# A change to a kernel

A Trainium2 kernel in raw Bass. Each change is traced through the code before it is run; then its result is given, and at the end why.

## The inputs

From the reference program:

~~~python
kernel_name = 'mk_seq_postln_d2_jaxref_r8_804cb2'
~~~

The reference program's inputs, by name, type and shape:

~~~text
L0_attn_x: float32 [2, 1024, 256]
L0_attn_w_qkv: float32 [256, 768]
L0_attn_w_out: float32 [256, 256]
L0_attn_b_out: float32 [256]
L0_ffn_W_up: float32 [1024, 256]
L0_ffn_W_gate: float32 [1024, 256]
L0_ffn_W_down: float32 [256, 1024]
L1_attn_Wq: float32 [256, 256]
L1_attn_Wkv: float32 [256, 128]
L1_attn_Wo: float32 [256, 256]
L1_attn_bo: float32 [256]
L1_ffn_w_gate: float32 [1024, 256]
L1_ffn_w_up: float32 [1024, 256]
L1_ffn_w_down: float32 [256, 1024]
~~~

## The kernel

This version passes the check below. Parts that the changes do not touch are left out, as marked.

~~~python
from contextlib import ExitStack
import numpy as np
import concourse.bass as bass
from concourse import mybir
ALU = mybir.AluOpType
ACT = mybir.ActivationFunctionType
AX = mybir.AxisListType
F32 = mybir.dt.float32
F32R = mybir.dt.float32r
BF16 = mybir.dt.bfloat16
I32 = mybir.dt.int32
P = 128
B, T, D = 2, 1024, 256
TOK = B * T
NT = TOK // P
TB = T // P
KD = D // P
H, HD = 16, 16
HG = 4
NG = H // HG
N = B * NG
E = 1024
KE = E // P
CH = 512
NC = TOK // CH
RING = 4
CT = CH // P
WIN, GLOB = 32, 64
PARTS = 3
Q_PART = (0, 0, 0, 1, 1, 2)
K_PART = (0, 1, 2, 0, 1, 0)
NPAIR = len(Q_PART)
# ... lines 33 to 36 left out
QUANT_EPS = 1e-8
# ... lines 38 to 46 left out
        self.index = index
        self.dot_rows = NPAIR * HD
        self.score_rows = self.dot_rows + (0 if index == 0 else NPOS)
        self.rows = self.score_rows + 2
# ... lines 51 to 64 left out
    lo, hi = half * CH, (half + 1) * CH
# ... lines 66 to 69 left out
def selected(layer, half, kt):
    lo, hi = columns_of(layer, half, kt)
    if layer.index == 0:
        return (kt * P, kt * P + P) if lo <= kt * P < hi else None
    j0 = key_tile(layer, kt)[0]
    a, b = max(lo, j0 - WIN), min(hi, j0 + P + WIN)
    return (a, b) if a < b else None
def plan(layer, group):
# ... lines 78 to 83 left out
    late, last = group >= 1, group == N - 1
    steps, given, given_next = [], 0, 0
    tail = [("values", nq - 1), ("evict", 1), ("norm", 1)]
    for n, (half, kt) in enumerate(quads):
# ... lines 88 to 107 left out
        if n >= 1:
            steps.append(("values", n - 1, 0))
            if quads[n - 1][0] != half:
                steps.append(("evict", quads[n - 1][0], 0))
        if n >= 2 and quads[n - 2][0] != quads[n - 1][0]:
# ... lines 113 to 120 stand in the diff
    return steps
def opening_of(layer, proj):
# ... lines 123 to 144 stand in the diff
        out.append(step)
        if step[0] == "values" and step[2] == 0:
# ... lines 147 to 153 stand in the diff
        self.nc, self.K, self.L, self.dram, self.i = nc, K, L, dram, i
        self.x_loaded = [sem(f"x_loaded{c}") for c in range(NC)] if i == 0 else None
        self.ident_loaded = sem("ident_loaded") if i == 0 else None
        self.w_loaded = sem("wqkv_loaded" + tag)
        self.ffn_loaded = sem("ffn_loaded0") if i == 0 else None
        self.xt_full = sem("xt_full" + tag)
        self.xt_act = sem("xt_act" + tag)
        self.xt_dve = sem("xt_dve" + tag)
        self.proj_full = sem("proj_full" + tag)
# ... lines 163 to 173 stand in the diff
        self.abs_sum = sem("abs_sum") if i == 0 else None
        self.total = sem("abs_total") if i == 0 else None
        self.tern = sem("ternary_step") if i == 0 else None
        self.width = NW = 3 * D if i == 0 else D + 2 * L.kv_width
        self.xt = prob[:].rearrange("p q h c -> p (q h c)").rearrange("p (k t) -> p k t", k=KD)
        self.part = [buf[:, BUFS - 1, :, :].rearrange("p h t -> p (h t)")[:, j * PARTS * CH:(j + 1) * PARTS * CH]
                     .rearrange("p (k c) -> p k c", k=PARTS) for buf in (K.qop, K.kop) for j in range(RING // 2)]
        self.rest = K.staging[:].rearrange("p (r c) -> p r c", r=RING)
        if i == 0:
            self.w = sb(stack, "wqkv", [P, KD, NW], F32)
# ... lines 184 to 190 stand in the diff
            self.xct, self.xc, self.vt, self.w = (t[:] for t in before_weights)
            self.cw = sb(stack, "cw", [P, 4, NT], F32)
            self.units = [(b, m, c) for b in range(B) for m in (KD, 0, 1) for c in range(2)]
            self.v_units = list(range(B))
        self.turns = [(c, s, k) for c in range(NC) for s in range(1 + i) for k in range(KD)]
# ... lines 196 to 198 left out
    def rows_of(self, m):
        return P if self.i == 0 or self.is_q(m) else self.L.kv_width
# ... lines 201 to 204 left out
    def steps(self, b):
        half, turned = len(self.units) // 2, len(self.turns) // 2
        units = [("unit", u) for u in range(b * half, (b + 1) * half)]
        turns = [("turn", n) for n in range(b * turned, (b + 1) * turned)]
        if self.i == 0:
# ... lines 210 to 226 stand in the diff
            pe.wait_ge(self.rest1, k + 1)
# ... lines 228 to 241 stand in the diff
        if i == 0 or self.is_q(m):
            g0 = b * NG + (m % KD) * (NG // KD)
            dst = (self.dram.q_parts if self.is_q(m) else self.dram.k_parts)[i][:, g0:g0 + NG // KD]
            dst = dst.rearrange("k g d (h t) -> (g d h) k t", t=T)[:, :, cols]
            sp.dma_start(dst, part[u % RING][0:r, :, :]).then_inc(self.sent[u % RING], 16)
        else:
            dst = self.dram.k_parts[i][:, b * NG:(b + 1) * NG].rearrange("k g d t -> (g d) k t")[:, :, cols]
            sp.dma_start(dst, part[u % RING][0:r, :, :]).then_inc(self.sent[u % RING], 16)
    def wait_sent(self, sp, u):
        for k in range(RING):
            sp.wait_ge(self.sent[k], 16 * self.sent_before(u, k))
# ... lines 253 to 264 stand in the diff
                               ).then_inc(self.xt_act, 1)
        elif what == "v":
            act.wait_ge(self.v_full, k + 1)
            src = ps[:, self.bank("v", k), :]
            if self.i == 0:
                b, c = self.v_units[k]
                for j in range(2):
                    nc.scalar.copy(self.K.v_all[:, b * NG:(b + 1) * NG, 2 * c + j, :],
                                   src[:, j * D:(j + 1) * D].rearrange("p (g d) -> p g d", g=NG)
                                   ).then_inc(self.v_done, 1)
# ... lines 275 to 277 left out
        elif what == "unit":
            b, m, c = self.units[k]
            r = self.rows_of(m)
            src = ps[:, self.bank("unit", k), :]
            act.wait_ge(self.proj_full, k + 1)
            if k >= RING:
                act.wait_ge(self.sent[k % RING], 16 * self.sent_before(k, k % RING))
            nc.scalar.activation(self.part[k % RING][0:r, 0, :], src[0:r, :], ACT.Copy,
                                 scale=0.25 if self.is_q(m) else 1.0).then_inc(self.part1, 1)
            if self.i == 1 and not self.is_q(m):
                nc.scalar.copy(self.vt[r:P, b, c * CH:(c + 1) * CH], src[r:P, :]).then_inc(self.vt_done, 1)
                if c == 0:
                    nc.scalar.copy(self.vt[r:P, b, T:T + GLOB], src[r:P, 0:GLOB]).then_inc(self.vt_done, 1)
            if k >= 1:
# ... lines 292 to 297 stand in the diff
        self.nc.scalar.copy(self.part[u % RING][0:r, 1, :], self.rest[0:r, u % RING, :]).then_inc(self.part2, 1)
    def third_part(self, dve, u):
# ... lines 300 to 329 stand in the diff
                                      ).then_inc(self.xt_dve, 1)
        elif what == "unit":
            b, m, c = self.units[k]
# ... lines 333 to 365 stand in the diff
        nc, K, ps, i, w = self.nc, self.K, self.K.ps, self.i, self.w
        if what in ("turn", "unit", "v"):
            self.freed(pe, (what, k))
        if what == "turn":
            c, s, half = self.turns[k]
            if i == 0 and half == 0:
                if c == 0:
                    pe.wait_ge(self.ident_loaded, 16)
                pe.wait_ge(self.x_loaded[c], 16)
# ... lines 375 to 381 stand in the diff
            bank = self.bank(what, k)
            if i == 0:
                b, c = self.v_units[k]
                for j in range(2):
                    t0 = b * T + (2 * c + j) * P
                    for half in range(KD):
                        last = nc.tensor.matmul(ps[:, bank, j * D:(j + 1) * D], self.xt[:, half, t0:t0 + P],
                                                w[:, half, 2 * D:3 * D], start=(half == 0), stop=(half == KD - 1))
            else:
                r = self.L.kv_width
                pe.wait_ge(self.vt_done, 3 * (k + 1))
                for t in range(TB):
                    j0 = GLOB + t * P
                    last = nc.tensor.transpose(ps[:, bank, t * HG * HD:(t + 1) * HG * HD],
                                               self.vt[r:P, k, j0:j0 + P], K.ident[r:P, r:P])
            last.then_inc(self.v_full, 1)
        elif what == "unit":
# ... lines 399 to 406 stand in the diff
                last = nc.tensor.matmul(ps[:, self.bank(what, k), :], w[:, half, m * P:(m + 1) * P],
                                        src[:, half, t0:t0 + CH], start=(half == 0), stop=(half == KD - 1))
            last.then_inc(self.proj_full, 1)
# ... lines 410 to 416 stand in the diff
        self.K, self.L, self.dram = K, L, dram
        self.loaded = [sem(f"operands_loaded{tag}{k}") for k in range(BUFS)]
        self.const_rows = [sem(f"constant_rows{tag}{k}") for k in range(2)]
        self.sent = [sem(f"parts_sent{tag}{k}") for k in range(RING)]
        self.loads = 2 * NPAIR + L.index
        self.consts = 1 + L.index
    def constants(self, sp, buf):
        L, kop, kpos = self.L, self.K.kop, self.dram.kpos
        sp.dma_start(kop[L.score_rows:L.rows, buf, :, :],
                     kpos[NPOS - 2:NPOS, 1:2, :].to_broadcast((2, L.key_sets, T))).then_inc(self.const_rows[buf // (BUFS - 1)], 16)
        if L.index == 1:
            sp.dma_start(kop[L.dot_rows:L.score_rows, buf, :, :], kpos).then_inc(self.const_rows[buf // (BUFS - 1)], 16)
# ... lines 429 to 435 stand in the diff
            sp.dma_start(kop[rows, buf, :, :],
                         k.rearrange("d (h t) -> d h t", t=T) if L.index == 0
                         else k.unsqueeze(1).to_broadcast((HD, L.key_sets, T))).then_inc(self.loaded[buf], 16)
        if L.index == 1:
            sp.dma_start(qop[L.dot_rows:L.score_rows, buf, :, :], self.dram.qpos[n]).then_inc(self.loaded[buf], 16)
def attend(nc, sem, sb, K, L, dram, prep):
    i = L.index
    tag = str(i)
    ps, attn, ident, identb, tri, keep = K.ps, K.attn, K.ident, K.identb, K.tri, K.keep
    RD, RS, RA = L.dot_rows, L.score_rows, L.rows
    quads = quads_of(L)
    units = units_of(L)
    NU, NX, NQ = len(units), HG * len(quads), len(quads)
    NM = HG * TB
    last_quad = [max(q for q in range(NQ) if quads[q][0] == half) for half in range(2)]
# ... lines 451 to 457 stand in the diff
    MH = HG if i == 0 else HG // 2
    v_staged = sem("v_staged" + tag)
    residual = prep.residual
    s_full = sem("s_full" + tag)
    max_done = sem("max_done" + tag)
# ... lines 463 to 471 left out
    t_full = sem("t_full" + tag)
    exp_done = sem("exp_done" + tag)
# ... lines 474 to 479 left out
    with ExitStack() as st:
# ... lines 481 to 485 left out
        prob = sb(st, "prob" + tag, [P, 2, HG, CH], F32)
        wf = K.staging
        mpart = sb(st, "mpart" + tag, [P, 2, P // 2], BF16)
        mrow = sb(st, "mrow" + tag, [P, P], BF16)
        ot = sb(st, "ot" + tag, [P, CH], F32)
# ... lines 491 to 496 stand in the diff
        block = st.enter_context(nc.Block())
        @block.sync
        def _(sp):
            def load_table(g):
                sp.dma_start(table[:, g % TABLES, :], dram.table[g % H]).then_inc(table_loaded[g % TABLES], 16)
            def send_rows(n):
                sp.wait_ge(m_copied, n + 1)
# ... lines 504 to 535 left out
            for j in range(3 if i == 1 else 0):
                if j >= 1:
                    sp.wait_ge(w_cut, 4 * j)
                wt = dram.ffn[1][j].rearrange("(k p) n -> p k n", p=P)
                sp.dma_start(wf[:].rearrange("p (k n) -> p k n", k=wt.shape[1]), wt).then_inc(w_loaded, 16)
            for n in range(N - 1):
                if 1 <= n <= N - BUFS:
                    sp.wait_ge(values_done, n * NQ)
                    operands.load(sp, n - 1 + BUFS)
                send_rows(n + 1)
        @block.gpsimd
        def _(pool):
# ... lines 548 to 558 stand in the diff
                for j in range(2):
                    pool.dma_start(K.bias[:, j, :], dram.bias[j].to_broadcast((P, D))).then_inc(K.tri_loaded, 16)
# ... lines 561 to 577 left out
            def step(group, steps):
                for what, k, later in steps:
                    n = group + later
                    if what == "exp" and k % MH == MH - 1 and diagonal[k // HG] is not None:
                        pool.wait_ge(exp_done, n * NX + (k + 1))
                        half, kt = quads[k // HG]
                        a, b = diagonal[k // HG]
                        j0, rows = key_tile(L, kt)
                        cells = prob[0:rows, k // HG % 2, k % HG + 1 - MH:k % HG + 1, a - half * CH:b - half * CH]
                        if i == 0:
                            nc.gpsimd.affine_select(out=cells, in_=cells, pattern=[[0, HG], [1, P]],
                                                    compare_op=ALU.is_ge, fill=zero, base=0, channel_multiplier=-1
                                                    ).then_inc(masked, 1)
                        else:
                            off = a - (j0 - WIN)
                            bits = cells.bitcast(I32)
                            nc.gpsimd.tensor_tensor(bits, bits, keep[0:rows, off:off + b - a].unsqueeze(1)
                                                    .to_broadcast((rows, MH, b - a)), ALU.mult
                                                    ).then_inc(masked, 1)
                    elif what == "stage":
                        if group >= 1:
                            pool.wait_ge(values_done, group * NQ)
                        if n == NG:
                            pool.wait_ge(proj.v_done, (2 - i) * len(proj.v_units))
                        stage(n, n % BUFS)
                    elif what == "cut":
                        j, cols = k // 2, slice(k % 2 * E, (k % 2 + 1) * E)
                        pool.wait_ge(w_loaded, 16 * (j + 1))
                        nc.gpsimd.tensor_copy(K.wffn[:, j, 0, cols], wf[:, cols]).then_inc(w_cut, 1)
                        pool.wait_ge(w_cut, 2 * k + 1)
                        nc.gpsimd.tensor_tensor(K.wffn[:, j, 1, cols], wf[:, cols],
# ... lines 609 to 616 stand in the diff
            for t in range(NT):
                nc.gpsimd.tensor_tensor(K.x[:, t, :], K.x[:, t, :], K.bias[:, i, :], ALU.add).then_inc(residual, 1)
            pool.wait_ge(residual, NT)
            all_groups(step)
        @block.vector
        def _(dve):
            def step(group, steps):
                for what, k, later in steps:
                    n = group + later
                    if what == "max":
                        h, qt, lo, hi = units[k]
# ... lines 628 to 640 left out
                        nc.vector.tensor_tensor_reduce(out=sums[k % 2][:, lo:hi], in0=scores, in1=mask, scale=1.0,
                                                       scalar=LOWEST, op0=ALU.add, op1=ALU.max,
                                                       accum_out=maxes[:, h, qt:qt + 1]).then_inc(max_done, 1)
# ... lines 644 to 659 left out
                    elif what == "norm":
# ... lines 661 to 663 left out
                        side = ps[:, SIDE, :].rearrange("p (a d) -> p a d", d=2 * HD)
# ... lines 665 to 679 left out
        def _(act):
            def step(group, steps):
                for what, k, later in steps:
                    n = group + later
                    if what == "exp":
                        half, kt = quads[k // HG]
                        lo, hi = columns_of(L, half, kt)
                        rows = key_tile(L, kt)[1]
                        q = k // HG
                        if k % HG == 0 and n * NQ + q >= 2:
# ... lines 690 to 696 stand in the diff
                        if k == 1:
                            act.wait_ge(o_turned, n * 2 + 1)
                        nc.scalar.copy(ot[:], ps[:, O_BANK, :]).then_inc(evicted, 1)
                    elif what in Projection.STEPS:
                        proj.act(act, what, k)
                    elif what in Preparation.STEPS:
                        prep.act(act, what, k)
            if i == 0:
                act.dma_start(proj.w[:], dram.wq[0].rearrange("(k p) n -> p k n", p=P)).then_inc(proj.w_loaded, 16)
            else:
                act.dma_start(proj.w[:, :, 0:D], dram.wq[1].rearrange("(k p) n -> p k n", p=P)
                              ).then_inc(proj.w_loaded, 16)
                act.dma_start(proj.w[:, :, D:proj.width], dram.wkv.rearrange("(k p) n -> p k n", p=P)
                              ).then_inc(proj.w_loaded, 16)
# ... lines 711 to 713 left out
        def _(pe):
            def score(k, par):
                h, qt, lo, hi = units[k]
                i0 = qt * P
                for a, b in cut(lo, hi):
                    last = nc.tensor.matmul(ps[:, S_BANK + 2 * (k % S_SLOTS) + a // CH, a % CH:a % CH + b - a],
# ... lines 720 to 733 stand in the diff
                start = True
                for v, a, b in ((1, 0, j0 + WIN), (2, j0 + WIN, j0 + 3 * WIN), (0, j0 + 3 * WIN, T)):
                    a, b = max(a, lo), min(b, hi)
                    if a < b:
                        last = mm(a, b, kop[0:RA, par, v, j0:j0 + rows], q[:, a:b], start)
                        start = False
                return last
            def values(qd, par):
                half, kt = quads[qd]
                lo, hi = columns_of(L, half, kt)
                vt_ = kt if key_tile(L, kt)[1] == P else TB
                opening = qd == 0 or quads[qd - 1][0] != half
# ... lines 746 to 751 left out
                for h in range(HG):
                    last = nc.tensor.matmul(ps[32 * h:32 * h + 32, O_BANK, lo % CH:lo % CH + hi - lo],
# ... lines 754 to 756 left out
                return last
            def step(group, steps):
                for what, k, later in steps:
                    n = group + later
                    b = n % BUFS
# ... lines 762 to 769 stand in the diff
                            pe.wait_ge(loaded[b], (n // BUFS + 1) * (16 * operands.loads))
                        if n * NU + k >= S_SLOTS:
                            pe.wait_ge(max_done, n * NU + (k + 1 - S_SLOTS))
                        score(k, b).then_inc(s_full, 1)
                    elif what == "rows":
# ... lines 775 to 777 left out
                        nc.tensor.transpose(ps[:, SIDE, :].bitcast(BF16)[:, 0:P],
                                            mpart[:].rearrange("p k u -> p (k u)"), identb[:]).then_inc(m_turned, 1)
                    elif what == "exp":
                        if n == 0 and k == 0:
                            proj.wait_all_read(pe)
# ... lines 783 to 791 stand in the diff
                            pe.wait_ge(evicted, n * 2 + 1)
                        elif k == 0 and n >= 1:
                            pe.wait_ge(evicted, n * 2)
                        pe.wait_ge(exp_done, n * NX + HG * (k + 1))
                        if diagonal[k] is not None:
                            pe.wait_ge(masked, HG // MH * (n * upto[-1] + upto[k]))
                        values(k, b).then_inc(values_done, 1)
                    elif what == "norm":
# ... lines 800 to 806 left out
                        for j in range(CT):
                            last = nc.tensor.transpose(ps[:, SIDE, j * P:(j + 1) * P], ot[:, j * P:(j + 1) * P],
# ... lines 809 to 816 left out
class Preparation:
    STEPS = ("gather", "turn_attn", "copy_attn", "project", "add", "inverse", "normalise", "turn_x", "high", "low")
    def __init__(self, nc, sem, sb, stack, K, L):
        tag = str(L.index)
        self.nc, self.K = nc, K
# ... lines 822 to 827 left out
        self.y_full = sem("y_full" + tag)
        self.n_full = sem("n_full" + tag)
        self.n_hi = sem("n_hi" + tag)
        self.n_lo = sem("n_lo" + tag)
        self.gate_full = sem("gate_full" + tag)
        self.added = [sem(f"added{tag}{s}") for s in range(2)]
# ... lines 834 to 839 left out
        self.wo = sb(stack, "wo" + tag, [P, KD, D], F32)
        self.ag = K.staging[:, 0:CT * D].rearrange("p (t d) -> p t d", t=CT)
# ... lines 842 to 848 stand in the diff
            t0 = CT * c % TB
            g0 = (CT * c // TB) * NG
# ... lines 851 to 885 left out
    def normalise(self, dve, c, second):
# ... lines 887 to 892 left out
    def inverse(self, pool, c, second):
# ... lines 894 to 901 left out
    def act(self, act, what, c):
        nc = self.nc
        if what == "high":
            if c >= 2:
                act.wait_ge(self.gate_full, KE * (c - 1))
            for k in range(KD):
                act.wait_ge(self.n_full, c * KD + k + 1)
                nc.scalar.copy(self.xs[:, c % 2, 0, k, :], self.bank(c, k)).then_inc(self.n_hi, 1)
    def pe(self, pe, what, c):
# ... lines 911 to 916 stand in the diff
                for j in range(CT):
                    last = nc.tensor.transpose(self.bank(c, k)[:, j * P:(j + 1) * P], self.ag[:, j, k * P:(k + 1) * P],
# ... lines 919 to 936 stand in the diff
                                               K.x[:, CT * c + j, k * P:(k + 1) * P], K.ident[:])
                last.then_inc(self.n_full, 1)
def feed_forward(nc, sem, sb, K, L, dram, prep):
    i = L.index
    tag = str(i)
    ps, x = K.ps, K.x
    last_layer = i == 1
    up_full = sem("up_full" + tag)
    gate_full = prep.gate_full
    silu_done = sem("silu_done" + tag)
    hid = sem("hid" + tag)
    h_hi = sem("h_hi" + tag)
    h_lo = sem("h_lo" + tag)
# ... lines 950 to 958 stand in the diff
        sg = sb(st, "sg" + tag, [P, 2, CH], F32)
        hf = sb(st, "hf" + tag, [P, 2, CH], F32)
        w = K.wffn
# ... lines 962 to 1075 left out
def build(nc, dram):
    layers = (Layer(0), Layer(1))
    dram.q_parts = [nc.dram_tensor(f"q_parts{i}", (PARTS, N, HD, HG * T), BF16, kind="Internal").ap()
                    for i in range(2)]
    dram.k_parts = [nc.dram_tensor(f"k_parts{i}", (PARTS, N, HD, (HG, 1)[i] * T), BF16, kind="Internal").ap()
                    for i in range(2)]
    with ExitStack() as top:
        def sb(stack, name, shape, dt):
            return stack.enter_context(nc.sbuf_tensor(name, shape, dt))
        def sem(name):
            return top.enter_context(nc.semaphore(name))
        K = Chip()
        K.ps = top.enter_context(nc.psum_tensor("ps", [P, 8, CH], F32))
        K.x = sb(top, "x", [P, NT, D], F32)
        K.ident = sb(top, "ident", [P, P], F32)
        K.identb = sb(top, "identb", [P, P], BF16)
        K.tri = sb(top, "tri", [P, T], BF16)
        K.keep = sb(top, "keep", [P, P + 2 * WIN], I32)
        K.tri_loaded = sem("const_loaded")
        K.ones = sb(top, "ones", [P, P], F32)
        K.power = sb(top, "power", [P, CT], F32)
        K.scales = sb(top, "scales", [P, 3], F32)
        K.bias = sb(top, "bias", [P, 2, D], F32)
        for L in layers:
            with ExitStack() as layer:
                with ExitStack() as early:
# ... lines 1102 to 1108 stand in the diff
                K.attn = sb(layer, f"attn{L.index}", [P, N, TB, HG * HD], F32)
                K.staging = sb(layer, f"staging{L.index}", [P, KD * E], F32)
                prep = Preparation(nc, sem, sb, layer, K, L)
                with ExitStack() as values:
# ... lines 1113 to 1115 left out
                    K.operands = Operands(nc, sem, K, L, dram)
                    attend(nc, sem, sb, K, L, dram, prep)
                feed_forward(nc, sem, sb, K, L, dram, prep)
# ... lines 1119 to 1121 left out
def three_parts(a):
    parts = []
# ... lines 1124 to 1128 left out
def constants():
# ... lines 1130 to 1134 left out
    high, low, unit = (pos // P * P).astype(np.float32), (pos % P).astype(np.float32), np.ones(T, np.float32)
# ... lines 1136 to 1175 left out
    dram = Dram()
    dram.x, dram.out = t["x"], out
    dram.ident, dram.identb, dram.tri, dram.keep = t["ident"], t["identb"], t["tri"], t["keep"]
    dram.kpos, dram.qpos, dram.table = t["kpos"], t["qpos"], t["table"]
    dram.wq, dram.wkv = (t["w_qkv0"], t["w_q1"]), t["w_kv1"]
    dram.wo, dram.bias = (t["w_out0"], t["w_out1"]), (t["b_out0"], t["b_out1"])
    dram.ffn = ((t["up0"], t["gate0"], t["down0"]), (t["gate1"], t["up1"], t["down1"]))
# ... lines 1183 to 1185 left out
~~~

## The check

Each version is built for the chip and then run in the instruction-level simulator with its race detector on. The run must end, and the outputs must be finite and agree with the reference within bounds. A version can fail by a data race, a semaphore race, a deadlock, NaN or inf, wrong values, a read of memory that it has not written, or a refusal by the build. The simulator fills memory that was never written with NaN and refuses most reads of bytes that still belong to an earlier tile.

## Change 1, to the kernel above

~~~diff
--- before.py
+++ after.py
@@ -113,8 +113,8 @@
             steps.append(("norm", quads[n - 2][0], 0))
         if n == rows_at and stream:
             steps.append(("rows", 0, 1))
-        if last and layer.index == 0 and n < 3:
-            steps.append(("ternary", n, 0))
+        if layer.index == 0 and 1 <= group <= 3 and selected(layer, half, kt) is None:
+            steps.append(("ternary", 4 * (group - 1) + kt, 0))
     if last:
         steps += [(what, k, 0) for what, k in tail]
         steps = with_preparation(steps, nq)
@@ -123,22 +123,25 @@
     first = proj.steps(0)
     behind = proj.steps(1) + [("flush", 0)]
     maxima = [("max", u, 1) for u in range(len(units_of(layer)))]
+    end = []
     if layer.index == 0:
-        at = first.index(("unit", 6))
-        first[at:at] = [("abs", j) for j in range(3)] + [("total", 0), ("threshold", 0)]
+        behind += [("abs", j) for j in range(3)]
+        end = [("total", 0, 0), ("threshold", 0, 0)]
     out = [(what, k, 0) for what, k in first]
     for n, unit in enumerate(maxima):
         out.append(unit)
         upto = [-(-len(behind) * m // (len(maxima) - 2)) for m in (n, n + 1)]
         out += [(what, k, 0) for what, k in behind[upto[0]:upto[1]]]
-    return out + [("parts", 0, 1), ("rows", 0, 1)]
+    return out + end + [("parts", 0, 1), ("rows", 0, 1)]
 def with_preparation(steps, nq):
     at = {2: [("gather", 0), ("turn_attn", 0), ("copy_attn", 0), ("gather", 1)],
-          4: [("project", 0), ("add", 0), ("turn_attn", 1), ("copy_attn", 1)],
-          5: [("inverse", 0)],
-          6: [("project", 1), ("add", 1), ("normalise", 0)],
-          7: [("inverse", 1)],
-          8: [("turn_x", 0), ("high", 0), ("low", 0), ("normalise", 1)],
+          3: [("project", 0)],
+          4: [("project", 1), ("add", 0)],
+          5: [("inverse", 0), ("turn_attn", 1), ("copy_attn", 1)],
+          6: [("project", 2), ("normalise", 0)],
+          7: [("project", 3), ("add", 1)],
+          8: [("inverse", 1)],
+          9: [("turn_x", 0), ("high", 0), ("low", 0), ("normalise", 1)],
           10: [("turn_x", 1), ("high", 1), ("low", 1)]}
     out = []
     for step in steps:
@@ -147,7 +150,7 @@
             out += [(what, c, 0) for what, c in at.get(step[1], ())]
     return out
 class Projection:
-    BANKS = (4, 5, 6)
+    BANKS, SIDE = (4, 5, 6), 7
     STEPS = ("weigh", "divide", "scale", "turn", "unit", "flush", "v", "abs", "total", "threshold", "ternary")
     def __init__(self, nc, sem, sb, stack, K, L, dram, prep, prob, before_weights):
         i, tag = L.index, str(L.index)
@@ -163,11 +166,13 @@
         self.part1 = sem("part1_done" + tag)
         self.rest1 = sem("rest1_done" + tag)
         self.part2 = sem("part2_done" + tag)
-        self.part3 = sem("part3_done" + tag)
+        self.part3 = [sem(f"part3_done{b}" + tag) for b in range(B)]
         self.sent = K.operands.sent
         self.v_full = sem("v_full" + tag)
         self.v_done = sem("v_done" + tag)
         self.vt_done = sem("vt_done" + tag) if i == 1 else None
+        self.weighed = sem("weighed") if i == 1 else None
+        self.cw_exp = sem("cw_exp") if i == 1 else None
         self.cw_step = sem("cw_step") if i == 1 else None
         self.xc_ready = sem("xc_ready") if i == 1 else None
         self.ones_set = sem("ones_set") if i == 0 else None
@@ -184,7 +189,8 @@
             self.wsum = sb(stack, "wsum", [P, 3], F32)
             self.thr = sb(stack, "thr", [P, 2, 3], F32)
             self.raw = [before_weights[0][:, j, :] for j in range(3)]
-            self.below = prep.xs[:].rearrange("p r s k c -> p (r s k c)")[:, 0:KD * E]
+            spare = prep.xs[:].rearrange("p r s k c -> p (r s k c)")
+            self.below, self.above = spare[:, 0:KD * E], spare[:, KD * E:]
             self.units = [(b, m, c) for b in range(B) for p in range(KD) for c in range(2) for m in (p, KD + p)]
             self.v_units = [(b, c) for b in range(B) for c in range(TB // 2)]
         else:
@@ -210,17 +216,22 @@
             vs = [("v", v) for v in range(b * 4, b * 4 + 4)]
             first = [o for j in range(4) for o in (*units[2 * j:2 * j + 2], vs[j])]
             return turns + first
+        if b == 1:
+            return turns + units + [("v", 1)]
         out = []
-        for j, c in enumerate((2 * b, 2 * b + 1)):
-            out += [("weigh", c), *turns[4 * j:4 * j + 2], ("divide", c), ("scale", c), *turns[4 * j + 2:4 * j + 4]]
-        return out + units + [("v", b)]
+        for c in range(2):
+            out += [("weigh", c), *turns[4 * c:4 * c + 2], ("divide", c), ("scale", c), *turns[4 * c + 2:4 * c + 4]]
+        out += [*units[:3], ("weigh", 2), *units[3:5], ("weigh", 3), units[5], ("v", 0)]
+        return out + [(what, c) for c in (2, 3) for what in ("divide", "scale")]
     def freed(self, pe, step):
         at = self.items.index(step) - len(self.BANKS)
         if at >= 0:
             self.wait_read(pe, *self.items[at])
     def wait_read(self, pe, what, k):
         if what == "turn":
-            pe.wait_ge(self.xt_dve if self.turns[k][2] else self.xt_act, k // KD + 1)
+            mine = self.copied_by_dve(k)
+            count = sum(self.copied_by_dve(n) == mine for n in range(k + 1))
+            pe.wait_ge(self.xt_dve if mine else self.xt_act, count)
         elif what == "v":
             pe.wait_ge(self.v_done, (2 - self.i) * (k + 1))
         else:
@@ -228,14 +239,24 @@
             if self.copies_before(k + 1):
                 pe.wait_ge(self.vt_done, self.copies_before(k + 1))
     def wait_all_read(self, pe):
-        pe.wait_ge(self.xt_act, len(self.turns) // 2)
-        pe.wait_ge(self.xt_dve, len(self.turns) // 2)
+        self.wait_turned(pe, len(self.turns) - 1)
         for what, k in (("v", len(self.v_units) - 1), ("unit", len(self.units) - 1)):
             self.wait_read(pe, what, k)
+    def half(self):
+        return len(self.units) // 2
+    def wait_third(self, engine, u):
+        b = u // self.half()
+        engine.wait_ge(self.part3[b], u % self.half() + 1)
+    def wait_turned(self, pe, n):
+        by_dve = [self.copied_by_dve(m) for m in range(n + 1)]
+        pe.wait_ge(self.xt_act, by_dve.count(False))
+        pe.wait_ge(self.xt_dve, by_dve.count(True))
+    def copied_by_dve(self, n):
+        return n < len(self.turns) // 2 and self.turns[n][2] == 1
     def send(self, sp, u):
         b, m, c = self.units[u]
         part, i = self.part, self.i
-        sp.wait_ge(self.part3, u + 1)
+        self.wait_third(sp, u)
         sp.wait_ge(self.part2, u + 1)
         r = self.rows_of(m)
         cols = slice(c * CH, (c + 1) * CH)
@@ -253,12 +274,12 @@
     def act(self, act, what, k):
         nc, ps = self.nc, self.K.ps
         if what == "divide":
-            act.wait_ge(self.cw_step, 4 * k + 1)
+            act.wait_ge(self.weighed, k + 1)
             nc.scalar.activation(self.cw[:, 1, CT * k:CT * k + CT], self.cw[:, 0, CT * k:CT * k + CT], ACT.Exp,
-                                 scale=-1.0).then_inc(self.cw_step, 1)
+                                 scale=-1.0).then_inc(self.cw_exp, 1)
         elif what == "turn":
             c, s, half = self.turns[k]
-            if half == 0:
+            if not self.copied_by_dve(k):
                 act.wait_ge(self.xt_full, k + 1)
                 dst = self.xct if s else self.xt
                 nc.scalar.copy(dst[:, half, c * CH:(c + 1) * CH], ps[:, self.bank("turn", k), :]
@@ -292,6 +313,12 @@
                 self.second_part(act, k - 1)
         elif what == "flush":
             self.second_part(act, len(self.units) - 1)
+        elif what == "abs":
+            act.wait_ge(self.ffn_loaded, 16 * 3)
+            if k >= 1:
+                act.wait_ge(self.abs_sum, k)
+            nc.scalar.activation(self.below, self.raw[k], ACT.Abs, accum_out=self.wsum[:, k:k + 1]
+                                 ).then_inc(self.abs_sum, 1)
     def second_part(self, act, u):
         r = self.rows_of(self.units[u][1])
         act.wait_ge(self.rest1, u + 1)
@@ -300,30 +327,50 @@
         r = self.rows_of(self.units[u][1])
         dve.wait_ge(self.part2, u + 1)
         self.nc.vector.tensor_tensor(self.part[u % RING][0:r, 2, :], self.rest[0:r, u % RING, :],
-                                     self.part[u % RING][0:r, 1, :], ALU.subtract).then_inc(self.part3, 1)
+                                     self.part[u % RING][0:r, 1, :], ALU.subtract).then_inc(self.part3[0], 1)
+    def third_part_behind(self, pool, u):
+        r = self.rows_of(self.units[u][1])
+        pool.wait_ge(self.part2, u + 1)
+        self.nc.gpsimd.tensor_tensor(self.part[u % RING][0:r, 2, :], self.rest[0:r, u % RING, :],
+                                     self.part[u % RING][0:r, 1, :], ALU.subtract).then_inc(self.part3[1], 1)
+    def pool(self, pool, what, k):
+        nc = self.nc
+        if what == "unit" and k - 1 >= self.half():
+            self.third_part_behind(pool, k - 1)
+        elif what == "flush":
+            self.third_part_behind(pool, len(self.units) - 1)
+        elif what == "ternary":
+            j, cols = k // 4, slice(k % 4 * CH, (k % 4 + 1) * CH)
+            pool.wait_ge(self.tern, 3 + 3 * k)
+            for which, side in enumerate((self.above, self.below)):
+                nc.gpsimd.tensor_scalar(side[:, cols], self.raw[j][:, cols], self.thr[:, which, j:j + 1], 0.0,
+                                        (ALU.is_gt, ALU.is_lt)[which], ALU.add).then_inc(self.tern, 1)
+            pool.wait_ge(self.tern, 5 + 3 * k)
+            nc.gpsimd.tensor_tensor(self.K.wffn[:, j, 0, cols], self.above[:, cols].bitcast(F32),
+                                    self.below[:, cols].bitcast(F32), ALU.subtract).then_inc(self.tern, 1)
     def dve(self, dve, what, k):
         nc, K, ps = self.nc, self.K, self.K.ps
         if what == "weigh":
             nc.vector.tensor_reduce(self.cw[:, 0, CT * k:CT * k + CT], K.x[:, CT * k:CT * k + CT, :], AX.X, ALU.add,
-                                    apply_absolute_value=True).then_inc(self.cw_step, 1)
+                                    apply_absolute_value=True).then_inc(self.weighed, 1)
         elif what == "divide":
             tiles = slice(CT * k, CT * k + CT)
-            dve.wait_ge(self.cw_step, 4 * k + 2)
+            dve.wait_ge(self.cw_exp, k + 1)
             nc.vector.tensor_scalar(self.cw[:, 2, tiles], self.cw[:, 1, tiles], 1.0, None, ALU.add
                                     ).then_inc(self.cw_step, 1)
-            dve.wait_ge(self.cw_step, 4 * k + 3)
+            dve.wait_ge(self.cw_step, 2 * k + 1)
             nc.vector.reciprocal(self.cw[:, 3, tiles], self.cw[:, 2, tiles]).then_inc(self.cw_step, 1)
         elif what == "scale":
-            dve.wait_ge(self.cw_step, 4 * k + 4)
-            if k >= 1:
-                dve.wait_ge(self.xt_full, self.turns.index((k - 1, 1, 1)) + 1)
+            dve.wait_ge(self.cw_step, 2 * k + 2)
+            if k >= 2:
+                dve.wait_ge(self.xt_full, self.turns.index((k - 2, 1, 1)) + 1)
             for t in range(CT):
-                nc.vector.tensor_scalar(self.xc[:, t, :], K.x[:, CT * k + t, :],
+                nc.vector.tensor_scalar(self.xc[:, k % 2 * CT + t, :], K.x[:, CT * k + t, :],
                                         self.cw[:, 3, CT * k + t:CT * k + t + 1], None, ALU.mult
                                         ).then_inc(self.xc_ready, 1)
         elif what == "turn":
             c, s, half = self.turns[k]
-            if half == 1:
+            if self.copied_by_dve(k):
                 dve.wait_ge(self.xt_full, k + 1)
                 dst = self.xct if s else self.xt
                 nc.vector.tensor_copy(dst[:, half, c * CH:(c + 1) * CH], ps[:, self.bank("turn", k), :]
@@ -333,33 +380,20 @@
             r = self.rows_of(m)
             dve.wait_ge(self.part1, k + 1)
             if k >= RING:
-                dve.wait_ge(self.part3, k - RING + 1)
+                self.wait_third(dve, k - RING)
             nc.vector.scalar_tensor_tensor(
                 out=self.rest[0:r, k % RING, :], in0=ps[0:r, self.bank("unit", k), :],
                 scalar=0.25 if self.is_q(m) else 1.0, in1=self.part[k % RING][0:r, 0, :],
                 op0=ALU.mult, op1=ALU.subtract).then_inc(self.rest1, 1)
-            if k >= 1:
+            if 1 <= k <= self.half():
                 self.third_part(dve, k - 1)
-        elif what == "flush":
-            self.third_part(dve, len(self.units) - 1)
-        elif what == "abs":
-            dve.wait_ge(self.ffn_loaded, 16 * 3)
-            nc.vector.tensor_reduce(self.wsum[:, k:k + 1], self.raw[k], AX.X, ALU.add,
-                                    apply_absolute_value=True).then_inc(self.abs_sum, 1)
         elif what == "threshold":
             dve.wait_ge(self.total, 1)
-            nc.vector.tensor_scalar(K.scales[:], ps[:, 0, 0:3], 1.0 / (D * E), QUANT_EPS, ALU.mult,
+            nc.vector.tensor_scalar(K.scales[:], ps[:, self.SIDE, 0:3], 1.0 / (D * E), QUANT_EPS, ALU.mult,
                                     ALU.add).then_inc(self.tern, 1)
             dve.wait_ge(self.tern, 1)
             for s in range(2):
                 nc.vector.tensor_scalar(self.thr[:, s, :], K.scales[:], 0.5 - s, None, ALU.mult).then_inc(self.tern, 1)
-        elif what == "ternary":
-            dve.wait_ge(self.tern, 3 + 2 * k)
-            nc.vector.tensor_scalar(self.below, self.raw[k], self.thr[:, 1, k:k + 1], None, ALU.is_lt
-                                    ).then_inc(self.tern, 1)
-            dve.wait_ge(self.tern, 4 + 2 * k)
-            nc.vector.scalar_tensor_tensor(out=K.wffn[:, k, 0, :], in0=self.raw[k], scalar=self.thr[:, 0, k:k + 1],
-                                           in1=self.below.bitcast(F32), op0=ALU.is_gt, op1=ALU.subtract).then_inc(self.tern, 1)
     def bank(self, what, k):
         return self.BANKS[self.items.index((what, k)) % len(self.BANKS)]
     def pe(self, pe, what, k):
@@ -375,7 +409,7 @@
             if s == 1 and half == 0:
                 pe.wait_ge(self.xc_ready, CT * (c + 1))
             for j in range(CT):
-                src = self.xc[:, j, half * P:(half + 1) * P] if s else K.x[:, CT * c + j, half * P:(half + 1) * P]
+                src = self.xc[:, c % 2 * CT + j, half * P:(half + 1) * P] if s else K.x[:, CT * c + j, half * P:(half + 1) * P]
                 last = nc.tensor.transpose(ps[:, self.bank(what, k), j * P:(j + 1) * P], src, K.ident[:])
             last.then_inc(self.xt_full, 1)
         elif what == "v":
@@ -399,8 +433,7 @@
             b, m, c = self.units[k]
             if k % (len(self.units) // 2) == 0:
                 pe.wait_ge(self.w_loaded, 16 * (1 + i))
-            pe.wait_ge(self.xt_act, (b * 2 + c + 1) * (1 + i))
-            pe.wait_ge(self.xt_dve, (b * 2 + c + 1) * (1 + i))
+            self.wait_turned(pe, (b * 2 + c + 1) * (1 + i) * KD - 1)
             src = self.xct if i == 1 and self.is_q(m) else self.xt
             t0 = b * T + c * CH
             for half in range(KD):
@@ -410,7 +443,7 @@
         elif what == "total":
             pe.wait_ge(self.abs_sum, 3)
             pe.wait_ge(self.ones_set, 1)
-            nc.tensor.matmul(ps[:, 0, 0:3], K.ones[:], self.wsum[:], start=True, stop=True).then_inc(self.total, 1)
+            nc.tensor.matmul(ps[:, self.SIDE, 0:3], K.ones[:], self.wsum[:], start=True, stop=True).then_inc(self.total, 1)
 class Operands:
     def __init__(self, nc, sem, K, L, dram):
         tag = str(L.index)
@@ -429,7 +462,7 @@
     def load(self, sp, n):
         L, qop, kop, buf = self.L, self.K.qop, self.K.kop, n % BUFS
         for r in range(NPAIR):
-            rows = slice(HD * r, HD * (r + 1))
+            rows = slice(r, NPAIR * HD, NPAIR)
             sp.dma_start(qop[rows, buf, :, :].rearrange("p h t -> p (h t)"),
                          self.dram.q_parts[L.index][Q_PART[r], n]).then_inc(self.loaded[buf], 16)
             k = self.dram.k_parts[L.index][K_PART[r], n]
@@ -451,7 +484,8 @@
     operands, qop, kop = K.operands, K.qop, K.kop
     loaded = operands.loaded
     S_SLOTS = 2
-    S_BANK, T_BANK, O_BANK, SIDE = 0, 4, 6, 7
+    S_BANK, O_BANK, SIDE = 0, 6, 7
+    T_BANKS, LAST_T_BANKS = (4, 5), (4, 5, 2, 3)
     table_loaded = [sem(f"alibi_table_loaded{k}") for k in range(TABLES)] if i == 1 else None
     fills = sem("constants_filled" + tag)
     FILLS = 2 + i
@@ -491,6 +525,10 @@
         rec = sb(st, "rec" + tag, [P, 2, CT * HG], F32)
         proj = Projection(nc, sem, sb, st, K, L, dram, prep, prob, K.before_weights)
         opening = opening_of(L, proj)
+        def exp_slots(n):
+            return LAST_T_BANKS if n == N - 1 else T_BANKS
+        def t_bank(n, k):
+            return exp_slots(n)[k % len(exp_slots(n))]
         def all_groups(step):
             for n in range(N):
                 step(n, plan(L, n))
@@ -548,11 +586,6 @@
             if i == 0:
                 nc.gpsimd.memset(K.ones[:], 1.0).then_inc(proj.ones_set, 1)
                 nc.gpsimd.memset(K.power[:], -0.5).then_inc(proj.ones_set, 1)
-                pool.wait_ge(proj.x_loaded[NC - 1], 16)
-                for j, wt in enumerate(dram.ffn[0]):
-                    wt = wt.rearrange("(k p) n -> p k n", p=P)
-                    pool.dma_start(proj.raw[j].rearrange("p (k n) -> p k n", k=wt.shape[1]), wt
-                                   ).then_inc(proj.ffn_loaded, 16)
                 pool.dma_start(K.identb[:], dram.identb).then_inc(K.tri_loaded, 16)
                 pool.dma_start(K.tri[:], dram.tri).then_inc(K.tri_loaded, 16)
                 pool.dma_start(K.keep[:], dram.keep).then_inc(K.tri_loaded, 16)
@@ -609,8 +642,17 @@
                                                 K.wffn[:, j, 0, cols].bitcast(F32), ALU.subtract).then_inc(w_cut, 1)
                     elif what == "inverse":
                         prep.inverse(pool, k, 0)
+                    elif what in Projection.STEPS:
+                        proj.pool(pool, what, k)
             zero = nc.gpsimd.to_reg(0.0) if i == 0 else None
-            pool.wait_ge(proj.v_done, (4, 1)[i] * 2 // (1 + i))
+            if i == 0:
+                pool.wait_ge(loaded[0], 16 * operands.loads)
+                for j, wt in enumerate(dram.ffn[0]):
+                    wt = wt.rearrange("(k p) n -> p k n", p=P)
+                    pool.dma_start(proj.raw[j].rearrange("p (k n) -> p k n", k=wt.shape[1]), wt
+                                   ).then_inc(proj.ffn_loaded, 16)
+            step(-1, opening)
+            pool.wait_ge(proj.v_done, (8, 1)[i])
             stage(0, 0)
             pool.wait_ge(proj.xt_full, len(proj.turns))
             pool.wait_ge(K.tri_loaded, 16 * 5)
@@ -690,7 +732,7 @@
                             act.wait_ge(values_done, n * NQ + (q - 1))
                         act.wait_ge(t_full, n * NX + (k + 1))
                         nc.scalar.activation(prob[0:rows, q % 2, k % HG, lo % CH:lo % CH + hi - lo],
-                                             ps[0:rows, T_BANK + k % 2, lo % CH:lo % CH + hi - lo],
+                                             ps[0:rows, t_bank(n, k), lo % CH:lo % CH + hi - lo],
                                              ACT.Exp).then_inc(exp_done, 1)
                     elif what == "evict":
                         act.wait_ge(values_done, n * NQ + (last_quad[k] + 1))
@@ -720,14 +762,14 @@
                                             qop[0:RD, par, h, i0:i0 + P],
                                             kop[0:RD, par, h if i == 0 else 0, a:b], start=True, stop=True)
                 return last
-            def shifted(k, par):
+            def shifted(k, par, bank):
                 half, kt = quads[k // HG]
                 h = k % HG
                 lo, hi = columns_of(L, half, kt)
                 j0, rows = key_tile(L, kt)
                 q = qop[0:RA, par, h, :]
                 def mm(a, b, lhs, rhs, start):
-                    return nc.tensor.matmul(ps[0:rows, T_BANK + k % 2, a % CH:a % CH + b - a], lhs, rhs, start=start,
+                    return nc.tensor.matmul(ps[0:rows, bank, a % CH:a % CH + b - a], lhs, rhs, start=start,
                                             stop=True, skip_group_check=True)
                 if i == 0:
                     return mm(lo, hi, kop[0:RA, par, h, j0:j0 + P], q[:, lo:hi], True)
@@ -762,8 +804,6 @@
                     if what == "max":
                         if k == 0:
                             if n == 0:
-                                if i == 0:
-                                    pe.wait_ge(proj.tern, 1)
                                 pe.wait_ge(operands.const_rows[0], 16 * operands.consts * (BUFS - 1))
                             elif n == BUFS - 1:
                                 pe.wait_ge(operands.const_rows[1], 16 * operands.consts)
@@ -783,9 +823,12 @@
                         if k == 0:
                             pe.wait_ge(m_sent, n * 32 + 32)
                             pe.wait_ge(v_staged, (n + 1) * (1 + i))
-                        if n * NX + k >= 2:
-                            pe.wait_ge(exp_done, n * NX + (k - 1))
-                        shifted(k, b).then_inc(t_full, 1)
+                        slots = len(exp_slots(n))
+                        if n == N - 1 and k == len(T_BANKS):
+                            pe.wait_ge(max_done, N * NU)
+                        if k >= slots or (n >= 1 and k < len(T_BANKS)):
+                            pe.wait_ge(exp_done, n * NX + k + 1 - (slots if k >= slots else len(T_BANKS)))
+                        shifted(k, b, t_bank(n, k)).then_inc(t_full, 1)
                     elif what == "values":
                         half = quads[k][0]
                         if k > 0 and half != quads[k - 1][0]:
@@ -842,7 +885,7 @@
         self.at = K.staging[:, CT * D:].rearrange("p (k c) -> p k c", k=KD)
         self.xs = sb(stack, "xs" + tag, [P, 2, 2, KD, CH], F32R)
     def bank(self, c, k):
-        return self.K.ps[:, (0, 2, 6, 6)[c] + k, :]
+        return self.K.ps[:, (0, 0, 6, 6)[c] + k, :]
     def dve(self, dve, what, c):
         nc, K = self.nc, self.K
         if what == "gather":
@@ -911,6 +954,8 @@
         nc, K = self.nc, self.K
         if what == "turn_attn":
             pe.wait_ge(self.gathered, c + 1)
+            if c == 1:
+                pe.wait_ge(self.added[0], 2)
             if c == 3:
                 pe.wait_ge(self.n_lo, KD * c)
             for k in range(KD):
@@ -919,18 +964,22 @@
                                                K.ident[:])
                 last.then_inc(self.a_full, 1)
         elif what == "project":
+            c, half = c // 2, c % 2
             if c == 0:
                 pe.wait_ge(self.wo_loaded, 16)
             pe.wait_ge(self.a_done, KD * (c + 1))
-            for half in range(2):
-                for j in range(2 * half, 2 * half + 2):
-                    for k in range(KD):
-                        last = nc.tensor.matmul(self.bank(c, half)[:, (j % 2) * D:(j % 2 + 1) * D],
-                                                self.at[:, k, j * P:(j + 1) * P], self.wo[:, k, :],
-                                                start=(k == 0), stop=(k == KD - 1))
-                last.then_inc(self.y_full, 1)
+            for j in range(2 * half, 2 * half + 2):
+                for k in range(KD):
+                    last = nc.tensor.matmul(self.bank(c, half)[:, (j % 2) * D:(j % 2 + 1) * D],
+                                            self.at[:, k, j * P:(j + 1) * P], self.wo[:, k, :],
+                                            start=(k == 0), stop=(k == KD - 1))
+            last.then_inc(self.y_full, 1)
         elif what == "turn_x":
             pe.wait_ge(self.normal[0], CT * (c + 1))
+            if c == 0:
+                pe.wait_ge(self.added[0], 4)
+            elif c == 1:
+                pe.wait_ge(self.n_lo, KD)
             for k in range(KD):
                 for j in range(CT):
                     last = nc.tensor.transpose(self.bank(c, k)[:, j * P:(j + 1) * P],
@@ -950,9 +999,9 @@
     down_full = sem("down_full" + tag)
     stored = sem("stored" + tag)
     pairs = [(0, 0), (0, 1)] if i == 0 else [(0, 0), (0, 1), (1, 0)]
-    between = {0: [("gather", 2)], 1: [("turn_attn", 2), ("copy_attn", 2)], 4: [("project", 2), ("add", 2)],
+    between = {0: [("gather", 2)], 1: [("turn_attn", 2), ("copy_attn", 2)], 4: [("project", 4), ("project", 5), ("add", 2)],
                5: [("inverse", 2), ("gather", 3)], 7: [("normalise", 2)], 9: [("turn_x", 2), ("high", 2), ("low", 2)],
-               12: [("turn_attn", 3), ("copy_attn", 3)], 14: [("project", 3), ("add", 3)], 15: [("inverse", 3)],
+               12: [("turn_attn", 3), ("copy_attn", 3)], 14: [("project", 6), ("project", 7), ("add", 3)], 15: [("inverse", 3)],
                17: [("normalise", 3)], 19: [("turn_x", 3), ("high", 3), ("low", 3)]}
     with ExitStack() as st:
         hs = sb(st, "hs" + tag, [P, KE, 2, CH], F32R)
@@ -1102,7 +1151,7 @@
                     if L.index == 0:
                         K.before_weights = [sb(early, "raw", [P, 3, KD * E], F32)]
                     else:
-                        K.before_weights = [sb(early, "xct", [P, KD, TOK], F32), sb(early, "xc", [P, CT, D], F32),
+                        K.before_weights = [sb(early, "xct", [P, KD, TOK], F32), sb(early, "xc", [P, 2 * CT, D], F32),
                                             sb(early, "vt", [P, B, T + GLOB], F32),
                                             sb(early, "wqkv1", [P, KD, D + 2 * L.kv_width], F32)]
                 K.wffn = sb(layer, f"ffn_parts{L.index}", [P, 3, 1 + L.index, KD * E], F32R)
~~~

### Trace

1. The diff, in order:
- `plan`: ternary moves to groups 1 to 3 of layer 0, 12 steps.
- `opening_of`: abs goes behind the units, total and threshold to the end.
- `with_preparation`: project becomes half-steps.
- `Projection`: SIDE bank 7; `part3` per batch; `weighed`/`cw_exp`; an `above` buffer; new layer 1 order; turn copies of batch 1 all on ScalarE; ScalarE abs; Pool third parts and ternary; `xc` doubled.
- `Operands.load`: partition step 6.
- `attend`: four exp banks in the last group; raw weights loaded after `loaded[0]`; Pool runs the opening.
- `Preparation`: chunk 1 moves to banks 0 and 1, with new waits.
- `feed_forward`: project indices doubled.

2. Ternary count. In layer 0, `selected` is None where `kt * P` lies outside the half's columns. Half 1 starts at 512, so kt 0 to 3 give None. k runs 0 to 11: j = k//4, cols = k%4*512, which covers 3×2048. Threshold gives `tern` 1+2 = 3. Trip 0 waits 3, adds two, waits 5, adds one. Trip 6 waits 21 and 23. Trip 11 waits 36 and ends at 39. These waits need ascending kt; the definition of `quads_of` is left out.

3. Where does ternary write? `raw` is [P,3,2048] F32 at the base of `early`, and `wffn` [P,3,1,2048] F32R takes the same base after `early` closes: 24 KiB each, in place. The subtract overwrites raw columns only after both compares are counted by `tern >= 5+3k`. `xs` holds 2*2*2*512 = 4096 elements, so `below` and `above` are 2048 each. ScalarE writes `below` in abs, ordered by abs_sum, total and tern before Pool. The pointer scalars `thr` are F32 [P,1] from VectorE, covered by `tern >= 3`. All operands are in SBUF, legal for GpSimd.

4. Who orders the new Pool writes before `xs` and `wffn` are used? High in the last group waits n_full, which follows turn_x, normalise and Pool's `inverse`, later on the Pool queue. The Trainium skill says the cores do not synchronise between Pool instructions, but each core takes its share in order and an instruction completes when all eight are done. So a later completion covers the ternary writes.

5. Total moves from bank 0 to 7. PE issues total, then rows into SIDE. Could rows overwrite the sums before they are read? VectorE's threshold reads bank 7, then itself waits `tern >= 1`, and only then continues toward the parts of the row maxima that rows consumes. The exact waits of rows are left out. Projection uses 4 to 6 and scores 0 to 3, so dropping PE's tern wait at max 0 exposes nothing.

6. Can the raw load hang? Pool waits `loaded[0] >= 192`, then issues loads, then runs the opening. Load 0 needs only group 0, from units 0 to 3 of batch 0, whose third parts are VectorE's at units 1 to 4, before max 0. ScalarE's abs waits 48 on `ffn_loaded` after flush, when those DMAs are issued. No cycle is visible.

7. `part3`. Layer 0 has 16 units, half 8. VectorE does thirds at k = 1..8 (u = 0..7) on `part3[0]`; Pool at k = 9..15 plus flush (u = 8..15) on `part3[1]`. Layer 1 has 12: VectorE u = 0..5, Pool 6..11. VectorE at k = 12 waits `wait_third(8)`: `part3[1] >= 1`. SP uses the same function. ScalarE reuses a part after `sent`. Each semaphore has one incrementing engine. Pool's reads wait `part2 >= u+1`, which follows rest1.

8. Turn counts. Layer 0 has 8 turns, layer 1 has 16. In layer 1, turns 1,3,5,7 are VectorE's and the other twelve ScalarE's. The first unit (b=0,c=0) calls `wait_turned(3)`: act 2, dve 2. The first of batch 1 calls `wait_turned(11)`: act 8, dve 4. The last needs 12 and 4. `wait_read` counts the same way.

9. `xc`. Scale 0 and 1 fill slots 0..3 and 4..7. Scale 2 waits for xt_full past turn (0,1,1), scale 3 past (1,1,1); both turns are already in the first half. PE reads `c % 2 * CT + j` after `CT*(c+1)`. Weighed reaches 4, and divide k waits weighed k+1, cw_exp k+1, cw_step 2k+1, then scale 2k+2. The order 0,1,2,3 holds. Early bytes with kv_width 64: 16384+8192+8704+3072 = 36352, below the 49152 of `wffn`.

10. Load rows: `slice(r, 96, 6)` gives rows r, r+6, .. r+90, sixteen each, and the six cover 0..95 once. q and k get the same permutation, so the dot products keep their terms. The partition step is in dim 0 of a DMA; the later dims stay inside a row.

11. Exp banks, last group n = 7. k=0 waits n*NX-1 and k=1 waits n*NX: the previous holders of 4 and 5. k=2 waits `max_done >= N*NU`, freeing banks 2 and 3. k=4 waits n*NX+1, the first user of bank 4; k=5 of 5; k=6 waits n*NX+3 for bank 2. ScalarE uses the same `t_bank`. Earlier groups with two slots reduce to n*NX+k-1, as before. Preparation now stays on 0 and 1, away from 2 and 3.

12. Banks 0 and 1 for both chunks. Turn_attn 0 comes after exp k=2, so maxima are done. Turn_attn 1 waits `added[0] >= 2`, turn_x 0 waits 4, turn_x 1 waits `n_lo >= 2`. Is an add two increments? Its body is left out; the two-bank y layout, with one y_full per bank, agrees with two. Add 0 follows project 1, add 1 follows project 3, low 0 precedes turn_x 1, so no wait points forward. `at` is rewritten by copy_attn 1 only after a_full, issued behind projects 0 and 1 on PE.

13. Doubled project indices in `between`: 4,5 map to chunk 2 and 6,7 to chunk 3, each half issued before its add. Pool's `v_done` constants are still 8 and 1, with the first stage after the opening; exp 0 waits v_staged and the opening does not, so that order closes.

14. Forecast: a pass is likeliest. The riskiest new access is the chunk 1 transpose into banks 0 and 1, closed by `pe.wait_ge(self.added[0], 2)` if an add counts twice. Remaining doubt lies there and in the left-out quad order; a failure would most likely be a bank race.

Verdict before the run: it passes the check (chance of passing: 75 in 100).

### Result

The version passed the check. It also gave the right result on a Trainium2 chip.

## Why change 1 passed

A near version failed with a semaphore race:

~~~text
SemaphoreRace: DVE (I-6838) waits for semaphore $239 cw_step >= 10, which can be met by DVE (I-6831) (incremented it to 10) and also by Activation (I-7937) (incremented it to 11): on hardware the wait may pass after either.
~~~

From that version to this one:

~~~diff
--- before.py
+++ after.py
@@ -172,4 +172,6 @@
         self.v_done = sem("v_done" + tag)
         self.vt_done = sem("vt_done" + tag) if i == 1 else None
+        self.weighed = sem("weighed") if i == 1 else None
+        self.cw_exp = sem("cw_exp") if i == 1 else None
         self.cw_step = sem("cw_step") if i == 1 else None
         self.xc_ready = sem("xc_ready") if i == 1 else None
@@ -273,7 +275,7 @@
         nc, ps = self.nc, self.K.ps
         if what == "divide":
-            act.wait_ge(self.cw_step, 4 * k + 1)
+            act.wait_ge(self.weighed, k + 1)
             nc.scalar.activation(self.cw[:, 1, CT * k:CT * k + CT], self.cw[:, 0, CT * k:CT * k + CT], ACT.Exp,
-                                 scale=-1.0).then_inc(self.cw_step, 1)
+                                 scale=-1.0).then_inc(self.cw_exp, 1)
         elif what == "turn":
             c, s, half = self.turns[k]
@@ -351,14 +353,14 @@
         if what == "weigh":
             nc.vector.tensor_reduce(self.cw[:, 0, CT * k:CT * k + CT], K.x[:, CT * k:CT * k + CT, :], AX.X, ALU.add,
-                                    apply_absolute_value=True).then_inc(self.cw_step, 1)
+                                    apply_absolute_value=True).then_inc(self.weighed, 1)
         elif what == "divide":
             tiles = slice(CT * k, CT * k + CT)
-            dve.wait_ge(self.cw_step, 4 * k + 2)
+            dve.wait_ge(self.cw_exp, k + 1)
             nc.vector.tensor_scalar(self.cw[:, 2, tiles], self.cw[:, 1, tiles], 1.0, None, ALU.add
                                     ).then_inc(self.cw_step, 1)
-            dve.wait_ge(self.cw_step, 4 * k + 3)
+            dve.wait_ge(self.cw_step, 2 * k + 1)
             nc.vector.reciprocal(self.cw[:, 3, tiles], self.cw[:, 2, tiles]).then_inc(self.cw_step, 1)
         elif what == "scale":
-            dve.wait_ge(self.cw_step, 4 * k + 4)
+            dve.wait_ge(self.cw_step, 2 * k + 2)
             if k >= 2:
                 dve.wait_ge(self.xt_full, self.turns.index((k - 2, 1, 1)) + 1)
~~~

The most fragile place is layer 1's sigmoid chain over `cw` (Exp of the negated sum, add 1, reciprocal). The new `steps` order puts `("weigh", 2)` and `("weigh", 3)` among the first units, ahead of divide 2.

In the near version one counter, `cw_step`, took all four increments of a chunk: VectorE's weigh, ScalarE's Exp, then VectorE's add and reciprocal. The waits 4k+1 to 4k+4 assumed chunk order. Chunks 0 and 1 leave it at 8, weigh 2 makes 9 and weigh 3 makes 10. Divide 2's add then waits `4 * k + 2` = 10, meant for the Exp. The message shows exactly that: DVE's wait for 10 can be met by DVE I-6831 (likely weigh 3) or by Activation I-7937, which made it 11. The add could therefore read `cw[:, 1]` before Exp wrote it.

Here `weighed` and `cw_step` are incremented by VectorE only, `cw_exp` by ScalarE only. `dve.wait_ge(self.cw_exp, k + 1)` asks 3 for chunk 2, which only the third Exp reaches. Weighs 2 and 3 raise `weighed` to 4 and raise no other counter.

The deciding rule, behind the message: a wait must not be satisfiable with the help of an increment that it did not count and that is ordered neither after the wait nor after the increments that it counted. The kernel before the change shared one counter safely because no step that raises `cw_step` stood between each weigh and its own divide, and the next weigh came after that divide.

The trace in hindsight. The forecast was right. Step 9 decided it for the real risk: its counts, weighed k+1, cw_exp k+1, cw_step 2k+1 and 2k+2, recount correctly. It did not say that weighs 2 and 3 now run ahead of divide 2, nor that one shared counter would fail at 10, so the reason for the split is missing. Steps 2, 4, 5 and 12 rested on left-out lines: the quad order, `inverse` and `normalise`, the waits of rows, and whether an add counts twice. The pass settles for the simulator that these raised no race and no deadlock; the chip run gave the right result.

To carry over. When a change moves one stage of a chain ahead of earlier chunks' later stages, recompute every threshold on any counter that two engines share, and check that every increment that a wait does not count is ordered after the wait or after the increments that it counts.
